# A change to a kernel

A Trainium2 kernel in raw Bass. Each change is traced through the code before it is run; then its result is given, and at the end why.

## The inputs

From the reference program:

~~~python
kernel_name = 'mk_xattn_seq_d2_seqx_r4_96f1b7'
~~~

The reference program's inputs, by name, type and shape:

~~~text
x: float32 [8, 256, 256]
ctx_1024: float32 [8, 256, 256]
L0_xattn_mmha_wq: float32 [256, 256]
L0_xattn_mmha_wq_b: float32 [256]
L0_xattn_mmha_wk: float32 [256, 256]
L0_xattn_mmha_wk_b: float32 [256]
L0_xattn_mmha_wv: float32 [256, 256]
L0_xattn_mmha_wv_b: float32 [256]
L0_xattn_mmha_wo: float32 [256, 256]
L0_xattn_mmha_wo_b: float32 [256]
L0_xattn_mha_wq: float32 [256, 256]
L0_xattn_mha_wq_b: float32 [256]
L0_xattn_mha_wk: float32 [256, 256]
L0_xattn_mha_wk_b: float32 [256]
L0_xattn_mha_wv: float32 [256, 256]
L0_xattn_mha_wv_b: float32 [256]
L0_xattn_mha_wo: float32 [256, 256]
L0_xattn_mha_wo_b: float32 [256]
L0_xattn_ln1_g: float32 [256]
L0_xattn_ln1_b: float32 [256]
L0_xattn_ln2_g: float32 [256]
L0_xattn_ln2_b: float32 [256]
L0_xattn_ln3_g: float32 [256]
L0_xattn_ln3_b: float32 [256]
L0_xattn_ffn_w1: float32 [256, 1024]
L0_xattn_ffn_b1: float32 [1024]
L0_xattn_ffn_w2: float32 [1024, 256]
L0_xattn_ffn_b2: float32 [256]
L1_xattn_sa_wq: float32 [256, 256]
L1_xattn_sa_bq: float32 [256]
L1_xattn_sa_wk: float32 [256, 256]
L1_xattn_sa_bk: float32 [256]
L1_xattn_sa_wv: float32 [256, 256]
L1_xattn_sa_bv: float32 [256]
L1_xattn_sa_wo: float32 [256, 256]
L1_xattn_sa_bo: float32 [256]
L1_xattn_ca_wq: float32 [256, 256]
L1_xattn_ca_bq: float32 [256]
L1_xattn_ca_wk: float32 [256, 256]
L1_xattn_ca_bk: float32 [256]
L1_xattn_ca_wv: float32 [256, 256]
L1_xattn_ca_bv: float32 [256]
L1_xattn_ca_wo: float32 [256, 256]
L1_xattn_ca_bo: float32 [256]
L1_xattn_ln1_g: float32 [256]
L1_xattn_ln1_b: float32 [256]
L1_xattn_ln2_g: float32 [256]
L1_xattn_ln2_b: float32 [256]
L1_xattn_ln3_g: float32 [256]
L1_xattn_ln3_b: float32 [256]
L1_xattn_router_w: float32 [256, 8]
L1_xattn_router_b: float32 [8]
L1_xattn_e_w1: float32 [8, 256, 1024]
L1_xattn_e_b1: float32 [8, 1024]
L1_xattn_e_w2: float32 [8, 1024, 256]
L1_xattn_e_b2: float32 [8, 256]
~~~

## The kernel

This version passes the check below. Parts that the changes do not touch are left out, as marked.

~~~python
from contextlib import ExitStack
import numpy as np
import concourse.bass as bass
from concourse import mybir
F32 = mybir.dt.float32
F32R = mybir.dt.float32r
BF16 = mybir.dt.bfloat16
U32 = mybir.dt.uint32
I32 = mybir.dt.int32
ALU = mybir.AluOpType
ACT = mybir.ActivationFunctionType
AX_X = mybir.AxisListType.X
P = 128
B, S, D = 8, 256, 256
H, DK = 16, 16
FF, E = 1024, 8
TILES = S // P
KC = D // P
FC = FF // P
HPC = H // KC
CALLS = 4
NCALL = CALLS * B
ALL_TILES = B * TILES
EPS = 1e-5
SCALE = DK ** -0.5
MASKED = -1e30
GROUP = 256
GT = GROUP // P
# ... lines 29 to 31 left out
SLOT_TILES = (TOP * B * S + E * (GROUP - 1)) // GROUP
assert SLOT_TILES % 2 == 1
PAIRS = SLOT_TILES // 2
# ... lines 35 to 49 left out
PRE, POST = (0, 1, FFN), (3, FINAL)
# ... lines 51 to 154 left out
def build(nc, t, out):
    with ExitStack() as ctx:
        def sb(name, shape, dt=F32):
            return ctx.enter_context(nc.sbuf_tensor(name, shape, dt))
        x_rows = nc.dram_tensor("x_rows", [P * ALL_TILES + 2 * GROUP, D], F32).ap()
        slots_x = nc.dram_tensor("slots_x", [X_TILES * GROUP, ROW], F32).ap()
        ident = sb("ident", [P, P])
        minus_half = sb("minus_half", [P, TILES])
# ... lines 163 to 171 left out
def attention_part(nc, t, x_rows, slots_x, ident, minus_half, eps, w1, w2, w1_next, w2_next, b1_expert, tile_expert, tile_source):
    with ExitStack() as ctx:
        def sb(name, shape, dt=F32):
            return ctx.enter_context(nc.sbuf_tensor(name, shape, dt))
# ... lines 176 to 179 left out
        def sem(name):
            return ctx.enter_context(nc.semaphore(name))
# ... lines 182 to 185 left out
        columns = sb("columns", [P, 3 * CALLS * KC + FC + 2 * len(PRE) * KC])
# ... lines 187 to 200 left out
        shift = {k: of_row(3 + len(POST) + i) for i, k in enumerate(POST)}
# ... lines 202 to 213 left out
        (hT_ffn, f_lo), (hidden, hidden_lo) = both_kinds(ctx, nc, "hT_ffn_final", [P, KC, S]), both_kinds(ctx, nc, "hidden", [P, FC, S])
        hT_of = dict.fromkeys((FFN, FINAL), hT_ffn)
        f_hi, hidden_hi = sb("f_hi", [P, KC, S], F32R), sb("hidden_hi", [P, FC, S], F32R)
# ... lines 217 to 223 left out
        before = sb("before", [P, P], BF16)
        ones = sb("ones", [P, P], BF16)
        logits = sb("logits", [P, TILES, E])
        index = sb("index", [P, TILES, E], U32)
# ... lines 228 to 246 left out
        both = sb("both", [P, TILES * E], BF16)
# ... lines 248 to 258 left out
        stats, mean_var, var_eps, rstd, offset = ({k: sb(f"{name}_{k}", [P, TILES] + more) for k in uses} for name, more in (("stats", [6]), ("mean_var", [2]), ("var_eps", []), ("rstd", []), ("offset", [])))
# ... lines 260 to 280 left out
        var_ready = sem("var_ready")
        rstd_ready = sem("rstd_ready")
        h_ready = sem("h_ready")
        scaled = sem("scaled")
        gained = sem("gained")
# ... lines 286 to 322 left out
        gate = sem("scatter_gate")
# ... lines 324 to 336 left out
        def bank(kind, lane, arg, j=0):
# ... lines 338 to 463 left out
        def _(pool):
# ... lines 465 to 471 left out
            def inverse_root(lane, stage):
                k = use(stage)
                pool.wait_ge(var_ready, nth("ln", lane, stage))
                other = norm_before(lane, stage)
# ... lines 476 to 512 left out
            def add_bias(lane, stage):
                if lane == 0 and stage == 0:
                    pool.wait_ge(loaded_row, 16)
                if lane == 0 and stage in loaded_bo:
                    pool.wait_ge(loaded_bo[stage], 16)
                pool.wait_ge(work_full, filled("T", lane, stage))
                pool.tensor_tensor(x[lane], x[lane], bo[stage].unsqueeze(1).to_broadcast([P, TILES, D]), ALU.add).then_inc(x_biased, 1)
            def split_rest(kind, rest, part, rest_ready, ready):
                def step(lane, c):
                    pool.wait_ge(rest_ready, nth(kind, lane, c))
                    pool.sem_inc(gate, 1)
                    pool.tensor_copy(part[1][:], rest[:]).then_inc(ready[1], 1)
                    pool.drain()
                    pool.tensor_tensor(part[2][:], rest[:], part[1][:], ALU.subtract).then_inc(ready[2], 1)
# ... lines 527 to 548 left out
        def _(pe):
# ... lines 550 to 574 left out
            def pair_products(dst, lhs, rhs, first, end):
                for m, (a, b) in enumerate(((0, 0), (1, 0), (0, 1))):
                    last = pe.matmul(dst, lhs[a], rhs[b], start=first and m == 0, stop=end and m == 2)
                return last
# ... lines 579 to 693 left out
            def turn(lane, c):
                n = CALL[c, lane]
                if n == NCALL - 1:
                    idle_at_end(lane, WARM_TURN)
                pe.wait_ge(u_ready, 2 * n + 2)
                for qt in range(TILES):
                    dst = take("turn", lane, c, qt)
                    for g in range(H // 4):
                        last = pe.transpose(dst[:, g * P:(g + 1) * P], u[:, g, qt * P:(qt + 1) * P], ident[:])
                    last.then_inc(work_full, 1)
# ... lines 704 to 747 left out
            def up(lane, j):
                if j == 0:
                    if lane == 0:
                        pe.wait_ge(w_low, FC)
                    pe.wait_ge(hT_ready, halved(lane, FFN))
                dst = take("up", lane, j)
                for m in range(2):
                    f = 2 * j + m
                    for k in range(KC):
                        last = pair_products(dst[:, m * S:(m + 1) * S], [w[:, k, f * P:(f + 1) * P] for w in (w1_hi, w1_lo)], [r[:, k, :] for r in (f_hi, f_lo)], k == 0, k == KC - 1)
                last.then_inc(work_full, 1)
            def down(lane, i):
                pe.wait_ge(hidden_ready, nth("up", lane, FC // 2 - 1))
                dst = take("down", lane, i)
                for f in range(FC):
                    last = pair_products(dst[:, 0:D], [part[:, f, i * P:(i + 1) * P] for part in (hidden_hi, hidden_lo)], [w[:, f, :] for w in (w2_hi, w2_lo)], f == 0, f == FC - 1)
                last.then_inc(work_full, 1)
# ... lines 765 to 769 left out
        def _(act):
# ... lines 771 to 802 left out
            def scale(lane, stage):
# ... lines 804 to 813 left out
            def first_part(kind, dst, bias, ready, stacked):
                def step(lane, c):
                    n = CALL[c, lane]
                    if n > 0:
                        act.wait_ge(stacked[(n - 1) % 3], STACKED * ((n - 1) // 3 + 1))
                    act.wait_ge(work_full, filled(kind, lane, c))
                    for half in range(KC):
                        last = act.activation(dst[:, half, :], bank(kind, lane, c)[:, half * S:(half + 1) * S], ACT.Identity, bias=bias[c][:, half:half + 1])
                    last.then_inc(ready, 1)
                    if kind == "q" and n < ACT_STACKS:
                        stack_q(n)
# ... lines 825 to 831 left out
            def ones_rows(i):
                act.activation(k_stack[i][PRODUCT_ROWS:SCORE_ROWS].rearrange("p h s -> p (h s)"), ident[PRODUCT_ROWS:SCORE_ROWS, 0:1].to_broadcast([SHIFT_PARTS, H * S]), ACT.Identity, bias=1.0).then_inc(ones_made, 1)
            def shift_T(lane, c):
                act.wait_ge(work_full, filled("shift", lane, c))
                act.activation(neg_max_T[0][:], bank("shift", lane, c)[0:H, 0:S], ACT.Copy).then_inc(shift_T_ready[0], 1)
            def values(lane, c):
# ... lines 838 to 842 left out
                act.sem_inc(v_ready, 1)
# ... lines 844 to 850 left out
            def out_T(lane, c):
# ... lines 852 to 856 left out
                act.sem_inc(freed("out_T", lane, c), 1)
            def up(lane, j):
                if j == 0 and lane > 0:
                    act.wait_ge(work_full, filled("down", lane - 1, TILES - 1))
                act.wait_ge(work_full, filled("up", lane, j))
                for m in range(2):
                    f = 2 * j + m
                    act.activation(hidden[:, f, :], bank("up", lane, j)[:, m * S:(m + 1) * S], ACT.Relu, bias=b1[:, f:f + 1])
                act.drain()
                act.sem_inc(freed("up", lane, j), 1)
                act.activation(hidden_hi[:, 2 * j:2 * j + 2, :], hidden[:, 2 * j:2 * j + 2, :], ACT.Copy).then_inc(hidden_high, 1)
# ... lines 868 to 872 left out
            def exps(lane, arg):
# ... lines 874 to 879 left out
                act.activation(probs_of(n, hd)[:, 0:width], s2[hd % 2][:, 0:width], ACT.Exp, scale=SCALE).then_inc(probs_ready, 1)
            def share(lane, i):
# ... lines 882 to 890 left out
        def _(dve):
            def norm(lane, stage):
# ... lines 893 to 897 left out
                other = norm_before(lane, stage)
                if other:
                    dve.wait_ge(rstd_ready, nth("ln", *other))
# ... lines 901 to 906 left out
                dve.sem_inc(var_ready, 1)
# ... lines 908 to 911 left out
            def apply_norm(lane, stage):
# ... lines 913 to 919 left out
                dve.wait_ge(rstd_ready, nth("ln", lane, stage))
# ... lines 921 to 927 left out
            def rest(kind, first, dst, bias, first_ready, ready):
                def step(lane, c):
                    if lane == 0 and c == 0 and kind == "q":
                        dve.wait_ge(loaded_columns, 16)
                    dve.wait_ge(first_ready, nth(kind, lane, c))
                    for half in range(KC):
                        dve.scalar_tensor_tensor(out=dst[:, half, :], in0=bank(kind, lane, c)[:, half * S:(half + 1) * S], scalar=bias[c][:, half:half + 1],
                                                 in1=first[:, half, :], op0=ALU.add, op1=ALU.subtract)
                    dve.drain()
                    dve.sem_inc(ready, 1)
                    dve.sem_inc(freed(kind, lane, c), 1)
                return step
            def row_max(lane, arg):
# ... lines 941 to 944 left out
                if CAUSAL[c]:
                    dve.tensor_tensor_reduce(src[:, 0:S], src[:, 0:S], mask_qk[:].rearrange("p b s -> p (b s)"), -1.0, -MASKED, ALU.add, ALU.min, neg_max[:, 1, hd:hd + 1])
                    dve.tensor_tensor_reduce(src[:, S:S + P], src[:, S:S + P], mask_qk[:, 1, :], -1.0, -MASKED, ALU.add, ALU.min, neg_max[:, 0, hd:hd + 1]).then_inc(s1_free, 1)
                else:
                    dve.tensor_reduce(neg_max[:, :, hd], src[:].rearrange("p (t s) -> p t s", t=TILES), AX_X, ALU.max, negate=True).then_inc(s1_free, 1)
                if hd == H - 1:
                    dve.drain()
                    dve.sem_inc(maxima_ready, 1)
            def rest_of_shift(lane, c):
                dve.wait_ge(shift_T_ready[0], nth("shift", lane, c))
                dve.tensor_tensor(neg_max_T[1][:], bank("shift", lane, c)[0:H, 0:S], neg_max_T[0][:], ALU.subtract).then_inc(shift_T_ready[1], 1)
                dve.drain()
                dve.sem_inc(freed("shift", lane, c), 1)
            def normalise(lane, c):
                take_o(filled("out_T", lane, c))
                for qt in range(TILES):
                    dve.wait_ge(work_full, filled("turn", lane, c, qt))
# ... lines 962 to 964 left out
                    dve.tensor_tensor(o[:, qt, :].rearrange("p (h d) -> p h d", d=DK), src[:, :, 0:DK],
                                      inv_sum[:, qt, :].unsqueeze(2).to_broadcast([P, H, DK]), ALU.mult).then_inc(freed("turn", lane, c, qt), 1)
                dve.drain()
                dve.sem_inc(o_ready, 1)
            def attended(lane, c):
                dve.wait_ge(work_full, filled("wo", lane, c))
                dve.wait_ge(x_biased, nth("bias", lane, c))
                dve.tensor_tensor(x[lane], x[lane], bank("wo", lane, c)[:].rearrange("p (t d) -> p t d", t=TILES), ALU.add).then_inc(freed("wo", lane, c), 1)
                dve.drain()
            def fed_forward(lane, i):
                dve.wait_ge(work_full, filled("down", lane, i))
                dve.wait_ge(x_biased, nth("bias", lane, FFN))
                dve.tensor_tensor(x[lane][:, i, :], x[lane][:, i, :], bank("down", lane, i)[:, 0:D], ALU.add).then_inc(x_ready, 1)
                dve.drain()
                dve.sem_inc(freed("down", lane, i), 1)
# ... lines 980 to 983 left out
            def rest_of_rows(lane, stage):
# ... lines 985 to 990 left out
                else:
# ... lines 992 to 994 left out
                    dve.sem_inc(freed("T", lane, stage), 1)
# ... lines 996 to 1003 left out
            def rest_of_hidden(lane, j):
                dve.wait_ge(hidden_high, nth("up", lane, j))
                f = slice(2 * j, 2 * j + 2)
                dve.tensor_tensor(hidden_lo[:, f, :], hidden[:, f, :], hidden_hi[:, f, :].bitcast(F32), ALU.subtract).then_inc(hidden_ready, 1)
            def choose(lane, stage):
                dve.wait_ge(work_full, filled("router", lane, stage))
                src = bank("router", lane, stage)[:, 0:TILES * E].rearrange("p (t e) -> p t e", e=E)
                dve.tensor_tensor(logits[:], src, router_b.unsqueeze(1).to_broadcast([P, TILES, E]), ALU.add).then_inc(freed("router", lane, stage), 1)
# ... lines 1012 to 1015 left out
            def pick(lane, stage):
# ... lines 1017 to 1024 left out
                dve.tensor_tensor(both[:].rearrange("p (t e) -> p t e", e=E), chosen[:, 0], chosen[:, 1], ALU.add).then_inc(both_ready, 1)
                dve.tensor_tensor(gap[:], ordered, top[:, :, 0:1].to_broadcast([P, TILES, E]), ALU.subtract).then_inc(gaps_ready, 1)
                dve.tensor_copy(x_row[lane][:, :, EXPERT], index[:, :, 0])
            def share(lane, i):
                if i == 1:
# ... lines 1030 to 1034 left out
                    dve.scalar_tensor_tensor(out=ratio[:], in0=gap[:, :, 1], scalar=-1.0, in1=total[:], op0=ALU.add, op1=ALU.mult).then_inc(gaps_ready, 1)
# ... lines 1036 to 1066 left out
            def give_slots(lane, stage):
# ... lines 1068 to 1073 left out
                dve.sem_inc(freed("rank", lane, stage), 1)
# ... lines 1075 to 1090 left out
            run({"ln": others(norm), "apply": others(apply_norm), "q": rest("q", q_part[0], q_rest, bq, q_part_ready[0], q_rest_ready), "k": rest("k", k_part[0], k_rest, bk, k_part_ready[0], k_rest_ready),
                 "max": row_max, "shift": rest_of_shift, "turn": normalise, "wo": attended, "T": rest_of_rows, "split": split, "ctx": split_context, "up": rest_of_hidden, "halve": halve, "down": fed_forward, "router": choose, "pick": pick, "rank": give_slots, "place": place, "share": share}, LAG["vector"])
            tiles_of_experts()
def moe_part(nc, t, out, x_rows, slots_x, ident, minus_half, eps, w1_first, w2_first, w1_next, w2_next, b1, tile_expert, tile_source):
    with ExitStack() as ctx:
        def sb(name, shape, dt=F32):
            return ctx.enter_context(nc.sbuf_tensor(name, shape, dt))
        def two(name, shape, dt=F32):
            return [sb(f"{name}{i}", shape, dt) for i in range(2)]
        def sem(name):
# ... lines 1101 to 1106 stand in the diff
        w2_hi, w2_lo = two("e_w2_hi", [P, FC, D], F32R), two("e_w2_lo", [P, FC, D], F32R)
        b1_e = two("e_b1_", [P, FC + 1])
        b2_e = two("e_b2_", [P, D])
        rows = two("rows", [P, GT, D])
        about = two("about", [P, GT, ROW - D])
        rows_hi, rows_lo = two("rows_hi", [P, KC, GROUP], F32R), two("rows_lo", [P, KC, GROUP], F32R)
        hidden = sb("e_hidden", [P, FC, GROUP])
        hidden_hi, hidden_lo = two("e_hidden_hi", [P, FC, GROUP], F32R), two("e_hidden_lo", [P, FC, GROUP], F32R)
        result = two("result", [P, GT, D])
        token, token_next = two("token", [P, GT], U32), two("token_next", [P, GT], U32)
        chosen = two("e_chosen", [P, GT])
        share = two("share", [P, GT])
        z = [sb(f"z{b}", [P, TILES, D]) for b in range(B)]
        stats = [sb(f"e_stats{b}", [P, TILES, 6]) for b in range(B)]
        mean_var = sb("e_mean_var", [P, ALL_TILES, 2])
        var_eps, rstd, offset = (sb(name, [P, ALL_TILES]) for name in ("e_var_eps", "e_rstd", "e_offset"))
        bank = [ctx.enter_context(nc.psum_tensor(f"moe{i}", [P, 512], F32)) for i in range(8)]
        up_bank, down_bank, turn_bank = bank[0:4], bank[4:6], bank[6:8]
        x_tiles = slots_x.rearrange("(s g p) d -> p (s g) d", p=P, g=GT)
        x_by_element = x_rows[0:P * ALL_TILES, :].rearrange("(p m) d -> p m d", p=P)
        gate = sem("gate")
        norm_loaded = sem("norm_loaded")
        w1_loaded = [sem(f"w1_loaded{i}") for i in range(2)]
        w2_loaded = [sem(f"w2_loaded{i}") for i in range(2)]
        b2_loaded = [sem(f"b2_loaded{i}") for i in range(2)]
        rows_loaded = [sem(f"rows_loaded{i}") for i in range(2)]
        about_loaded = [sem(f"about_loaded{i}") for i in range(2)]
# ... lines 1134 to 1144 left out
        b1_loaded = [sem(f"b1_loaded{i}") for i in range(2)]
        down_full = sem("down_full")
        row_data_ready = sem("row_data_ready")
        row_data_taken = sem("row_data_taken")
        result_ready = sem("result_ready")
        added = [sem(f"added{i}") for i in range(2)]
# ... lines 1151 to 1162 stand in the diff
            def expert(s):
                return sp.value_load(tile_expert[0:1, bass.ds(s, 1)], min_val=0, max_val=E - 1)
            def source(s):
                return sp.value_load(tile_source[0:1, bass.ds(s, 1)], min_val=0, max_val=E * EXPERT_TILES)
            def fetch_first(e, i):
                sp.dma_start(w1[i][:], t["expert_w1"][:, bass.ds(e * KC, KC), :]).then_inc(w1_loaded[i], 16)
            def fetch_second(e, i):
                sp.dma_start(w2[i][:], t["expert_w2"][:, bass.ds(e * FC, FC), :]).then_inc(w2_loaded[i], 16)
            def fetch_bias(e, i):
                sp.dma_start(b2_e[i][:].unsqueeze(1), t["expert_b2"][bass.ds(e, 1), :].partition_broadcast(P)).then_inc(b2_loaded[i], 16)
            def fetch_rows(at, i):
                sp.dma_start(rows[i][:], x_tiles[:, bass.ds(at * GT, GT), 0:D]).then_inc(rows_loaded[i], 16)
            def fetch_about(at, i):
                sp.dma_start(about[i][:], x_tiles[:, bass.ds(at * GT, GT), D:ROW]).then_inc(about_loaded[i], 16)
            def fetch_first_bias(e, i):
                sp.dma_start(b1_e[i][:].unsqueeze(1), b1[:, bass.ds(e, 1), :]).then_inc(b1_loaded[i], 16)
            fetch_rows(0, 0)
            sp.sem_inc(w1_loaded[1], 16)
# ... lines 1181 to 1183 left out
            sp.sem_inc(w2_loaded[1], 16)
            sp.wait_ge(w1_lo_ready, QUARTERS)
# ... lines 1186 to 1188 left out
            sp.wait_ge(w2_lo_ready, QUARTERS)
# ... lines 1190 to 1194 left out
            sp.wait_ge(row_data_ready, 1)
            fetch_about(2 * EXPERT_TILES, 0)
            sp.wait_ge(hidden_ready, QUARTERS)
            fetch_first_bias(2, 0)
            def step(n, i, e, at):
                sp.wait_ge(rows_T_full, n + 1)
                fetch_rows(at, i)
                sp.wait_ge(w1_lo_ready, (n + 1) * QUARTERS)
                fetch_first(e, i)
                sp.wait_ge(w2_lo_ready, (n + 1) * QUARTERS)
                fetch_second(e, i)
                sp.wait_ge(row_data_ready, n + 1)
# ... lines 1207 to 1226 stand in the diff
                sp.wait_ge(added[i], ADDED * (PAIRS + 2 - i))
# ... lines 1228 to 1237 stand in the diff
            def add_rows(n, i, nth):
                pool.wait_ge(row_data_ready, n + 1)
                pool.wait_ge(result_ready, n + 1)
                pool.sem_inc(gate, 1)
                pool.tensor_tensor(result[i][:], result[i][:], share[i][:].unsqueeze(2).to_broadcast([P, GT, D]), ALU.mult)
                pool.drain()
                pool.wait_ge(added[1 - i], ADDED * nth)
                pool.sem_inc(gate, 1)
                pool.tensor_copy(token[i][:], token_next[i][:]).then_inc(row_data_taken, 1)
                pool.drain()
                for m in range(GT):
                    pool.indirect_dma_start(x_rows, bass.IndirectOffsetOnAxis(ap=token[i][:, m:m + 1], axis=0), result[i][:, m, :], None, compute_op=ALU.add).then_inc(added[i], 16)
            for i in range(2):
                pool.memset(result[i][:], 0.0)
                pool.iota(token[i][:], pattern=[[1, GT]], base=P * ALL_TILES + i * GROUP, channel_multiplier=GT)
            pool.drain()
            pool.sem_inc(row_data_taken, 1)
# ... lines 1255 to 1283 stand in the diff
                pe.wait_ge(rows_loaded[i], 16 * nth)
                for k in range(KC):
                    for m in range(GT):
                        last = pe.transpose(turn_bank[i][:, k * GROUP + m * P:k * GROUP + (m + 1) * P], rows[i][:, m, k * P:(k + 1) * P], ident[:])
                last.then_inc(rows_T_full, 1)
            def pair_products(dst, lhs, rhs, first, end):
# ... lines 1290 to 1301 stand in the diff
                        for k in range(KC):
# ... lines 1303 to 1309 stand in the diff
                            pe.wait_ge(w2_lo_ready, n * QUARTERS + f // 2 + 1)
# ... lines 1311 to 1316 stand in the diff
                    pe.transpose(down_bank[1][:, 0:P], ident[:], ident[:])
# ... lines 1318 to 1333 stand in the diff
                if q == 0 and nth is not None:
                    act.wait_ge(w1_loaded[i], 16 * nth)
                cols = slice(q * 2 * P, (q + 1) * 2 * P)
                act.activation(w1_hi[i][:, :, cols], w1[i][:, :, cols], ACT.Copy).then_inc(w1_hi_ready, 1)
            def second_high(i, nth):
                if nth is not None:
                    act.wait_ge(w2_loaded[i], 16 * nth)
                for q in range(QUARTERS):
                    act.activation(w2_hi[i][:, 2 * q:2 * q + 2, :], w2[i][:, 2 * q:2 * q + 2, :], ACT.Copy).then_inc(w2_hi_ready, 1)
# ... lines 1343 to 1354 stand in the diff
                        f = 2 * q + m
                        last = act.activation(hidden[:, f, :], up_bank[q][:, m * GROUP:(m + 1) * GROUP], ACT.Gelu, bias=b1_e[i][:, f:f + 1])
                    last.then_inc(hidden_ready, 1)
                    act.drain()
                    act.activation(hidden_hi[i][:, 2 * q:2 * q + 2, :], hidden[:, 2 * q:2 * q + 2, :], ACT.Copy).then_inc(hidden_hi_ready, 1)
            for q in range(QUARTERS):
# ... lines 1361 to 1381 stand in the diff
                dve.wait_ge(w1_hi_ready, s * QUARTERS + q + 1)
                cols = slice(q * 2 * P, (q + 1) * 2 * P)
                dve.tensor_tensor(w1_lo[i][:, :, cols], w1[i][:, :, cols], w1_hi[i][:, :, cols].bitcast(F32), ALU.subtract).then_inc(w1_lo_ready, 1)
            def second_low(s, i, q):
                dve.wait_ge(w2_hi_ready, s * QUARTERS + q + 1)
                dve.tensor_tensor(w2_lo[i][:, 2 * q:2 * q + 2, :], w2[i][:, 2 * q:2 * q + 2, :], w2_hi[i][:, 2 * q:2 * q + 2, :].bitcast(F32), ALU.subtract).then_inc(w2_lo_ready, 1)
            def rows_low(n, i):
                dve.wait_ge(rows_hi_ready, n + 1)
                dve.tensor_tensor(rows_lo[i][:].rearrange("p k g -> p (k g)"), turn_bank[i][:], rows_hi[i][:].bitcast(F32).rearrange("p k g -> p (k g)"), ALU.subtract).then_inc(rows_lo_ready, 1)
            def hidden_low(n, i, q):
                dve.wait_ge(hidden_hi_ready, n * QUARTERS + q + 1)
                dve.tensor_tensor(hidden_lo[i][:, 2 * q:2 * q + 2, :], hidden[:, 2 * q:2 * q + 2, :], hidden_hi[i][:, 2 * q:2 * q + 2, :].bitcast(F32), ALU.subtract).then_inc(hidden_lo_ready, 1)
            def row_data(i, nth, loads):
                dve.wait_ge(about_loaded[i], 16 * loads)
                dve.wait_ge(b1_loaded[i], 16 * loads)
                if nth is not None:
                    dve.wait_ge(row_data_taken, nth)
                dve.tensor_copy(token_next[i][:], about[i][:, :, 0].bitcast(U32))
                dve.tensor_scalar(chosen[i][:], about[i][:, :, 1], b1_e[i][:, FC:FC + 1], 1.0, ALU.is_equal, ALU.subtract)
                dve.drain()
                dve.tensor_tensor(chosen[i][:], chosen[i][:], about[i][:, :, 2], ALU.add)
                dve.drain()
                dve.scalar_tensor_tensor(out=share[i][:], in0=chosen[i][:], scalar=-1.0, in1=chosen[i][:], op0=ALU.mult, op1=ALU.max).then_inc(row_data_ready, 1)
            def add_bias(n, i, nth):
                dve.wait_ge(b2_loaded[i], 16 * nth)
# ... lines 1407 to 1412 stand in the diff
            for q in range(QUARTERS):
                second_low(0, 0, q)
            for q in range(QUARTERS):
                first_low(1, 1, q)
                hidden_low(0, 0, q)
# ... lines 1418 to 1424 stand in the diff
                        first_low(n + 1, 1 - i, q)
                        hidden_low(n, i, q)
                    rows_low(n + 1, 1 - i)
                    for q in range(QUARTERS):
# ... lines 1429 to 1435 stand in the diff
                    dve.bn_stats(stats[b][:, m, :], z[b][:, m, :])
# ... lines 1437 to 1471 stand in the diff
PRE_NORMS = ["L0_xattn_ln1", "L0_xattn_ln2", "L0_xattn_ln3"]
POST_NORMS = ["L1_xattn_ln1", "L1_xattn_ln2"]
def packed(a):
    def by_rows(w):
        return w.reshape(-1, P, w.shape[-1]).transpose(1, 0, 2)
    def by_heads(w):
        return by_rows(w).reshape(P, KC, HPC, KC, DK).transpose(0, 1, 3, 4, 2).reshape(P, KC, D)
    def column(v):
        return v.reshape(-1, P).T
# ... lines 1481 to 1489 left out
    out["columns"] = np.concatenate([column_by_heads(a[b.format("q")]) for _, b in ATTENTION] + [column_by_heads(a[b.format("k")]) for _, b in ATTENTION]
                                    + [column(a[b.format("v")]) for _, b in ATTENTION] + [column(a["L0_xattn_ffn_b1"])]
                                    + [column(a[n + "_g"]) for n in PRE_NORMS] + [column(a[n + "_b"]) for n in PRE_NORMS], axis=1)
    out["row"] = np.concatenate([a[b.format("o")] for _, b in ATTENTION[0:2]] + [a["L0_xattn_ffn_b2"]] + [a[n + "_g"] for n in POST_NORMS] + [a[n + "_b"] for n in POST_NORMS]
                                + [a["L1_xattn_router_b"]] + [a[b.format("o")] for _, b in ATTENTION[2:4]])
    out["expert_w1"] = a["L1_xattn_e_w1"].reshape(E * KC, P, FF).transpose(1, 0, 2)
    out["expert_w2"] = a["L1_xattn_e_w2"].reshape(E * FC, P, D).transpose(1, 0, 2)
# ... lines 1497 to 1502 stand in the diff
    from concourse.bass_utils import run_bass_kernel_spmd
    nc = bacc.Bacc("TRN2", target_bir_lowering=False, num_devices=1)
    arrays, tensors = {}, {}
    for name, value in packed({name: np.asarray(value) for name, value in inputs.items()}).items():
        a = np.ascontiguousarray(value)
# ... lines 1508 to 1513 left out
~~~

## The check

Each version is built for the chip and then run in the instruction-level simulator with its race detector on. The run must end, and the outputs must be finite and agree with the reference within bounds. A version can fail by a data race, a semaphore race, a deadlock, NaN or inf, wrong values, a read of memory that it has not written, or a refusal by the build. The simulator fills memory that was never written with NaN and refuses most reads of bytes that still belong to an earlier tile.

## Change 1, to the kernel above

~~~diff
--- before.py
+++ after.py
@@ -1101,6 +1101,8 @@
             return ctx.enter_context(nc.semaphore(name))
         gain = sb("ln3_gain", [P, D])
         shift = sb("ln3_shift", [P, D])
+        columns = sb("ln3_columns", [P, 2 * KC])
+        turned = two("turned", [P, KC, TILES * P])
         w1 = [w1_first[0], w1_next[0]]
         w2 = [w2_first[0], w2_next[0]]
         w1_hi, w1_lo = two("e_w1_hi", [P, KC, FF], F32R), two("e_w1_lo", [P, KC, FF], F32R)
@@ -1151,12 +1153,17 @@
         z_loaded = [sem(f"z_loaded{b}") for b in range(B)]
         var_ready, rstd_ready, offset_ready = sem("e_var_ready"), sem("e_rstd_ready"), sem("e_offset_ready")
         normal_ready, gained = sem("normal_ready"), sem("e_gained")
+        z_turned, z_scaled, z_back = sem("z_turned"), sem("z_scaled"), sem("z_back")
         y_ready = sem("y_ready")
         y_out = sem("y_out")
         QUARTERS = FC // 2
         ADDED = 16 * GT
         last_tile = SLOT_TILES - 1
-        GAIN_BY_DVE = (3, 6)
+        LOOPED = PAIRS - 1
+        TURNED = (2, 4)
+        GAIN_BY_POOL = (0, 1, 3, 5, 6)
+        ENDED = (0, 1, 3, 2, 5, 4, 6, 7)
+        GROUPS = ((0,), (1,), (2, 3), (4, 5), (6, 7))
         block = ctx.enter_context(nc.Block())
         @block.sync
         def _(sp):
@@ -1207,20 +1214,24 @@
                 fetch_about(at, i)
                 sp.wait_ge(hidden_ready, (n + 1) * QUARTERS)
                 fetch_first_bias(e, i)
-            with sp.Fori(0, PAIRS) as j:
+            with sp.Fori(0, LOOPED) as j:
                 for i in (1, 0):
                     n = j * 2 + 2 - i
                     e, next_e, at = expert(n + 2), expert(n + 1), source(n + 2)
                     step(n, i, e, at)
                     sp.wait_ge(result_ready, n)
                     fetch_bias(next_e, 1 - i)
+            last_e = expert(last_tile)
+            sp.wait_ge(result_ready, last_tile - 1)
+            fetch_bias(last_e, 0)
+            sp.dma_start(columns[:], t["end_columns"]).then_inc(norm_loaded, 16)
             for i in range(2):
-                sp.wait_ge(w1_loaded[i], 16 * (PAIRS + 1))
-                sp.wait_ge(w2_loaded[i], 16 * (PAIRS + 1))
-                sp.wait_ge(b2_loaded[i], 16 * (PAIRS + 1))
-                sp.wait_ge(rows_loaded[i], 16 * (PAIRS + 2 - i))
-                sp.wait_ge(about_loaded[i], 16 * (PAIRS + 2 - i))
-                sp.wait_ge(b1_loaded[i], 16 * (PAIRS + 2 - i))
+                sp.wait_ge(w1_loaded[i], 16 * PAIRS)
+                sp.wait_ge(w2_loaded[i], 16 * PAIRS)
+                sp.wait_ge(b2_loaded[i], 16 * (PAIRS + 1 - i))
+                sp.wait_ge(rows_loaded[i], 16 * (PAIRS + 1 - i))
+                sp.wait_ge(about_loaded[i], 16 * (PAIRS + 1 - i))
+                sp.wait_ge(b1_loaded[i], 16 * (PAIRS + 1 - i))
             sp.dma_start(gain[:], t["end_gain"].partition_broadcast(P)).then_inc(norm_loaded, 16)
             sp.dma_start(shift[:], t["end_shift"].partition_broadcast(P)).then_inc(norm_loaded, 16)
             for i in range(2):
@@ -1228,10 +1239,10 @@
             for b in range(B):
                 sp.dma_start(z[b][:], x_by_element[:, b * TILES:(b + 1) * TILES, :]).then_inc(z_loaded[b], 16)
             out_rows = out.rearrange("b (t p) d -> p (b t) d", p=P)
-            for b in range(B):
-                sp.wait_ge(y_ready, b + 1)
+            for b in ENDED:
+                sp.wait_ge(y_ready, ENDED.index(b) + 1)
                 sp.dma_start(out_rows[:, b * TILES:(b + 1) * TILES, :], z[b][:]).then_inc(y_out, 16)
-            sp.wait_ge(norm_loaded, 16 * 2)
+            sp.wait_ge(norm_loaded, 16 * 3)
             sp.wait_ge(y_out, 16 * B)
         @block.gpsimd
         def _(pool):
@@ -1255,29 +1266,41 @@
             for i in range(2):
                 for m in range(GT):
                     pool.indirect_dma_start(x_rows, bass.IndirectOffsetOnAxis(ap=token[i][:, m:m + 1], axis=0), result[i][:, m, :], None).then_inc(added[i], 16)
-            with pool.Fori(0, PAIRS) as j:
+            with pool.Fori(0, LOOPED) as j:
                 for i in (1, 0):
                     n = j * 2 + 2 - i
                     add_rows(n - 1, 1 - i, j + 2 - i)
-            add_rows(last_tile, 0, PAIRS + 1)
-            def inverse_root(pair):
-                both = slice(pair * 2 * TILES, (pair + 1) * 2 * TILES)
-                pool.wait_ge(var_ready, pair + 1)
-                pool.tensor_tensor(rstd[:, both], var_eps[:, both], minus_half[:, 0:1].to_broadcast([P, 2 * TILES]), ALU.pow).then_inc(rstd_ready, 1)
+            add_rows(last_tile - 2, 0, PAIRS)
+            add_rows(last_tile - 1, 1, PAIRS + 1)
+            pool.wait_ge(row_data_ready, last_tile + 1)
+            pool.wait_ge(added[1], ADDED * (PAIRS + 1))
+            pool.sem_inc(gate, 1)
+            pool.tensor_copy(token[0][:], token_next[0][:]).then_inc(row_data_taken, 1)
+            pool.drain()
+            for m in range(GT):
+                pool.wait_ge(result_ready, last_tile + 1 + m)
+                pool.sem_inc(gate, 1)
+                pool.tensor_tensor(result[0][:, m, :], result[0][:, m, :], share[0][:, m:m + 1].to_broadcast([P, D]), ALU.mult)
+                pool.drain()
+                pool.indirect_dma_start(x_rows, bass.IndirectOffsetOnAxis(ap=token[0][:, m:m + 1], axis=0), result[0][:, m, :], None, compute_op=ALU.add).then_inc(added[0], 16)
+            def inverse_root(g):
+                some = slice(GROUPS[g][0] * TILES, (GROUPS[g][-1] + 1) * TILES)
+                pool.wait_ge(var_ready, g + 1)
+                pool.tensor_tensor(rstd[:, some], var_eps[:, some], minus_half[:, 0:1].to_broadcast([P, len(GROUPS[g]) * TILES]), ALU.pow).then_inc(rstd_ready, 1)
             def gain_of(b):
                 pool.wait_ge(normal_ready, b + 1)
                 pool.tensor_tensor(z[b][:], z[b][:], gain[:].unsqueeze(1).to_broadcast([P, TILES, D]), ALU.mult).then_inc(gained, 1)
-            pool.wait_ge(norm_loaded, 16 * 2)
+            pool.wait_ge(norm_loaded, 16 * 3)
             inverse_root(0)
             inverse_root(1)
             gain_of(0)
             inverse_root(2)
             gain_of(1)
             inverse_root(3)
-            gain_of(2)
-            for b in range(3, B):
-                if b not in GAIN_BY_DVE:
-                    gain_of(b)
+            gain_of(3)
+            inverse_root(4)
+            gain_of(5)
+            gain_of(6)
         @block.tensor
         def _(pe):
             def turn(n, i, nth):
@@ -1290,12 +1313,12 @@
                 for m, (a, b) in enumerate(((0, 0), (1, 0), (0, 1))):
                     last = pe.matmul(dst, lhs[a], rhs[b], start=first and m == 0, stop=end and m == 2)
                 return last
-            def up(n, i, quarters=range(QUARTERS)):
+            def up(n, i, quarters=range(QUARTERS), first=False):
                 if quarters[0] == 0:
                     pe.wait_ge(rows_lo_ready, n + 1)
                 for q in quarters:
                     pe.wait_ge(w1_lo_ready, n * QUARTERS + q + 1)
-                    if not isinstance(n, int):
+                    if not first:
                         pe.wait_ge(hidden_ready, (n - 1) * QUARTERS + q + 1)
                     for m in range(2):
                         f = 2 * q + m
@@ -1303,7 +1326,7 @@
                             last = pair_products(up_bank[q][:, m * GROUP:(m + 1) * GROUP], [w[i][:, k, f * P:(f + 1) * P] for w in (w1_hi, w1_lo)],
                                                  [r[i][:, k, :] for r in (rows_hi, rows_lo)], k == 0, k == KC - 1)
                     last.then_inc(up_full, 1)
-            def down(n, i):
+            def down(n, i, apart=False):
                 for m in range(GT):
                     for f in range(FC):
                         if m == 0 and f % 2 == 0:
@@ -1311,6 +1334,8 @@
                             pe.wait_ge(hidden_lo_ready, n * QUARTERS + f // 2 + 1)
                         last = pair_products(down_bank[i][:, m * D:(m + 1) * D], [h[i][:, f, m * P:(m + 1) * P] for h in (hidden_hi, hidden_lo)],
                                              [w[i][:, f, :] for w in (w2_hi, w2_lo)], f == 0, f == FC - 1)
+                    if apart and m < GT - 1:
+                        last.then_inc(down_full, 1)
                 last.then_inc(down_full, 1)
             def idle(turns):
                 for _ in range(turns):
@@ -1318,16 +1343,37 @@
             idle(WARM_ROWS)
             turn(0, 0, 1)
             idle(WARM_HALVES)
-            up(0, 0, range(0, 2))
+            up(0, 0, range(0, 2), first=True)
             turn(1, 1, 1)
-            up(0, 0, range(2, QUARTERS))
-            with pe.Fori(0, PAIRS) as j:
+            up(0, 0, range(2, QUARTERS), first=True)
+            with pe.Fori(0, LOOPED) as j:
                 for i in (1, 0):
                     n = j * 2 + 2 - i
                     up(n, i)
                     turn(n + 1, 1 - i, j + 2)
                     down(n - 1, 1 - i)
-            down(last_tile, 0)
+            up(last_tile - 1, 1)
+            turn(last_tile, 0, PAIRS + 1)
+            down(last_tile - 2, 0)
+            down(last_tile - 1, 1)
+            up(last_tile, 0)
+            down(last_tile, 0, apart=True)
+            def turn_rows(u):
+                b = TURNED[u]
+                pe.wait_ge(normal_ready, b + 1)
+                for k in range(KC):
+                    for m in range(TILES):
+                        last = pe.transpose(up_bank[u][:, k * TILES * P + m * P:k * TILES * P + (m + 1) * P], z[b][:, m, k * P:(k + 1) * P], ident[:])
+                last.then_inc(z_turned, 1)
+            def turn_back(u):
+                pe.wait_ge(z_scaled, u + 1)
+                for m in range(TILES):
+                    for k in range(KC):
+                        last = pe.transpose(turn_bank[u][:, m * D + k * P:m * D + (k + 1) * P], turned[u][:, k, m * P:(m + 1) * P], ident[:])
+                last.then_inc(z_back, 1)
+            for u in range(len(TURNED)):
+                turn_rows(u)
+                turn_back(u)
         @block.scalar
         def _(act):
             def first_high(i, nth, q):
@@ -1343,12 +1389,13 @@
             def rows_high(n, i):
                 act.wait_ge(rows_T_full, n + 1)
                 act.activation(rows_hi[i][:].rearrange("p k g -> p (k g)"), turn_bank[i][:], ACT.Copy).then_inc(rows_hi_ready, 1)
-            def step(n, i, nth, quarters=range(QUARTERS)):
+            def step(n, i, nth, quarters=range(QUARTERS), first=False):
                 if quarters[0] == 0:
                     act.wait_ge(b1_loaded[i], 16 * nth)
                 for q in quarters:
-                    first_high(1 - i, nth, q)
-                    if not isinstance(n, int):
+                    if n is not last_tile:
+                        first_high(1 - i, nth, q)
+                    if not first:
                         act.wait_ge(hidden_lo_ready, (n - 1) * QUARTERS + q + 1)
                     act.wait_ge(up_full, n * QUARTERS + q + 1)
                     for m in range(2):
@@ -1361,21 +1408,41 @@
                 first_high(0, None, q)
             rows_high(0, 0)
             second_high(0, None)
-            step(0, 0, 1, range(0, 2))
+            step(0, 0, 1, range(0, 2), first=True)
             rows_high(1, 1)
-            step(0, 0, 1, range(2, QUARTERS))
-            with act.Fori(0, PAIRS) as j:
+            step(0, 0, 1, range(2, QUARTERS), first=True)
+            with act.Fori(0, LOOPED) as j:
                 for i in (1, 0):
                     n = j * 2 + 2 - i
                     step(n, i, j + 2 - i)
                     rows_high(n + 1, 1 - i)
                     second_high(i, j + 1)
-            for b in range(B):
-                act.wait_ge(offset_ready, b // 2 + 1)
+            step(last_tile - 1, 1, PAIRS)
+            rows_high(last_tile, 0)
+            second_high(1, PAIRS)
+            act.wait_ge(down_full, last_tile - 1)
+            second_high(0, PAIRS)
+            step(last_tile, 0, PAIRS + 1)
+            def normal(b):
+                act.wait_ge(offset_ready, [b in group for group in GROUPS].index(True) + 1)
                 for m in range(TILES):
                     at = b * TILES + m
                     last = act.activation(z[b][:, m, :], z[b][:, m, :], ACT.Identity, scale=rstd[:, at:at + 1], bias=offset[:, at:at + 1])
                 last.then_inc(normal_ready, 1)
+            def scale_turned(u):
+                act.wait_ge(z_turned, u + 1)
+                for k in range(KC):
+                    last = act.activation(turned[u][:, k, :], up_bank[u][:, k * TILES * P:(k + 1) * TILES * P], ACT.Identity, scale=columns[:, k:k + 1], bias=columns[:, KC + k:KC + k + 1])
+                last.then_inc(z_scaled, 1)
+            act.wait_ge(norm_loaded, 16 * 3)
+            for b in range(4):
+                normal(b)
+            scale_turned(0)
+            for b in range(4, 6):
+                normal(b)
+            scale_turned(1)
+            for b in range(6, B):
+                normal(b)
         @block.vector
         def _(dve):
             def first_low(s, i, q):
@@ -1407,6 +1474,12 @@
                 dve.wait_ge(added[i], ADDED * nth)
                 dve.wait_ge(down_full, n + 1)
                 dve.tensor_tensor(result[i][:], down_bank[i][:].rearrange("p (g d) -> p g d", g=GT), b2_e[i][:].unsqueeze(1).to_broadcast([P, GT, D]), ALU.add).then_inc(result_ready, 1)
+            def add_bias_apart():
+                dve.wait_ge(b2_loaded[0], 16 * (PAIRS + 1))
+                dve.wait_ge(added[0], ADDED * (PAIRS + 1))
+                for m in range(GT):
+                    dve.wait_ge(down_full, last_tile + 1 + m)
+                    dve.tensor_tensor(result[0][:, m, :], down_bank[0][:, m * D:(m + 1) * D], b2_e[0][:], ALU.add).then_inc(result_ready, 1)
             for q in range(QUARTERS):
                 first_low(0, 0, q)
             rows_low(0, 0)
@@ -1418,7 +1491,7 @@
                 if q == 1:
                     rows_low(1, 1)
             row_data(0, None, 1)
-            with dve.Fori(0, PAIRS) as j:
+            with dve.Fori(0, LOOPED) as j:
                 for i in (1, 0):
                     n = j * 2 + 2 - i
                     for q in range(QUARTERS):
@@ -1429,7 +1502,21 @@
                         second_low(n, i, q)
                     row_data(i, n, j + 2 - i)
                     add_bias(n - 1, 1 - i, j + 1)
-            add_bias(last_tile, 0, PAIRS + 1)
+            for q in range(QUARTERS):
+                first_low(last_tile, 0, q)
+                hidden_low(last_tile - 1, 1, q)
+            rows_low(last_tile, 0)
+            for q in range(QUARTERS):
+                second_low(last_tile - 1, 1, q)
+            row_data(1, last_tile - 1, PAIRS)
+            add_bias(last_tile - 2, 0, PAIRS)
+            for q in range(QUARTERS):
+                second_low(last_tile, 0, q)
+            row_data(0, last_tile, PAIRS + 1)
+            add_bias(last_tile - 1, 1, PAIRS)
+            for q in range(QUARTERS):
+                hidden_low(last_tile, 0, q)
+            add_bias_apart()
             def moments(b):
                 dve.wait_ge(z_loaded[b], 16)
                 for m in range(TILES):
@@ -1437,35 +1524,41 @@
                 dve.drain()
                 for m in range(TILES):
                     dve.bn_aggr(mean_var[:, b * TILES + m, :], stats[b][:, m, :])
-            def variances(pair):
-                both = slice(pair * 2 * TILES, (pair + 1) * 2 * TILES)
-                moments(2 * pair)
-                moments(2 * pair + 1)
-                dve.drain()
-                dve.tensor_scalar(var_eps[:, both], mean_var[:, both, 1], EPS, None, ALU.add).then_inc(var_ready, 1)
-            def offset_of(pair):
-                both = slice(pair * 2 * TILES, (pair + 1) * 2 * TILES)
-                dve.wait_ge(rstd_ready, pair + 1)
-                dve.scalar_tensor_tensor(out=offset[:, both], in0=mean_var[:, both, 0], scalar=-1.0, in1=rstd[:, both], op0=ALU.mult, op1=ALU.mult).then_inc(offset_ready, 1)
+            def variances(g):
+                some = slice(GROUPS[g][0] * TILES, (GROUPS[g][-1] + 1) * TILES)
+                for b in GROUPS[g]:
+                    moments(b)
+                dve.drain()
+                dve.tensor_scalar(var_eps[:, some], mean_var[:, some, 1], EPS, None, ALU.add).then_inc(var_ready, 1)
+            def offset_of(g):
+                some = slice(GROUPS[g][0] * TILES, (GROUPS[g][-1] + 1) * TILES)
+                dve.wait_ge(rstd_ready, g + 1)
+                dve.scalar_tensor_tensor(out=offset[:, some], in0=mean_var[:, some, 0], scalar=-1.0, in1=rstd[:, some], op0=ALU.mult, op1=ALU.mult).then_inc(offset_ready, 1)
             def gain_of(b):
                 dve.wait_ge(normal_ready, b + 1)
                 dve.tensor_tensor(z[b][:], z[b][:], gain[:].unsqueeze(1).to_broadcast([P, TILES, D]), ALU.mult)
                 dve.drain()
             def shift_of(b):
-                if b in GAIN_BY_DVE:
+                if b in GAIN_BY_POOL:
+                    dve.wait_ge(gained, GAIN_BY_POOL.index(b) + 1)
+                else:
                     gain_of(b)
+                dve.tensor_tensor(z[b][:], z[b][:], shift[:].unsqueeze(1).to_broadcast([P, TILES, D]), ALU.add).then_inc(y_ready, 1)
+            def take_back(u):
+                dve.wait_ge(z_back, u + 1)
+                dve.tensor_copy(z[TURNED[u]][:].rearrange("p t d -> p (t d)"), turn_bank[u][:]).then_inc(y_ready, 1)
+            dve.wait_ge(norm_loaded, 16 * 3)
+            for g in range(len(GROUPS)):
+                variances(g)
+                if g > 0:
+                    offset_of(g - 1)
+            shift_of(0)
+            offset_of(len(GROUPS) - 1)
+            for b in ENDED[1:]:
+                if b in TURNED:
+                    take_back(TURNED.index(b))
                 else:
-                    dve.wait_ge(gained, b + 1 - sum(other < b for other in GAIN_BY_DVE))
-                dve.tensor_tensor(z[b][:], z[b][:], shift[:].unsqueeze(1).to_broadcast([P, TILES, D]), ALU.add).then_inc(y_ready, 1)
-            dve.wait_ge(norm_loaded, 16 * 2)
-            for pair in range(B // 2):
-                variances(pair)
-                if pair > 0:
-                    offset_of(pair - 1)
-            shift_of(0)
-            offset_of(B // 2 - 1)
-            for b in range(1, B):
-                shift_of(b)
+                    shift_of(b)
 _OUT = ((B, S, D), "float32")
 ATTENTION = [("L0_xattn_mmha_w{}", "L0_xattn_mmha_w{}_b"), ("L0_xattn_mha_w{}", "L0_xattn_mha_w{}_b"),
              ("L1_xattn_sa_w{}", "L1_xattn_sa_b{}"), ("L1_xattn_ca_w{}", "L1_xattn_ca_b{}")]
@@ -1497,6 +1590,7 @@
     out["expert_b1"] = a["L1_xattn_e_b1"].reshape(E, FC, P).transpose(2, 0, 1)
     out["expert_b2"] = a["L1_xattn_e_b2"]
     out["end_gain"], out["end_shift"] = a["L1_xattn_ln3_g"], a["L1_xattn_ln3_b"]
+    out["end_columns"] = np.concatenate([column(a["L1_xattn_ln3_g"]), column(a["L1_xattn_ln3_b"])], axis=1)
     return out
 def kernel(**inputs):
     from concourse import bacc
~~~

### Trace

1. Hunks in order.
- Allocations: adds `columns` [P,4], `turned0/1` [P,2,256], and semaphores `z_turned`, `z_scaled`, `z_back`. Constants are `LOOPED`, `TURNED`, `GAIN_BY_POOL`, `ENDED`, `GROUPS`.
- SP: the loop runs `LOOPED` trips, then adds `fetch_bias(last_e, 0)` and the `columns` DMA. Final waits and output order change.
- Pool: the loop is shorter and tiles 20, 21, 22 are peeled. Tile 22 is split by `m`, and the roots go by `GROUPS`.
- PE: flag `first`, `down(..., apart=True)` with an extra `down_full` increment, peeled tiles, `turn_rows`/`turn_back` on `up_bank[u]` and `turn_bank[u]`.
- ACT: peeled tiles, a wait on `down_full`, `normal`, `scale_turned`.
- DVE: `add_bias_apart`, peeled tiles, grouped variances, `take_back`.
- Host: `end_columns`.

2. Numbers. `TOP` is on an unseen line; with 2, `SLOT_TILES` = 6136//256 = 23, so PAIRS = 11, last_tile = 22, LOOPED = 10. The four `up_bank` entries indexed by q give QUARTERS = 4, FC = 8. The loops cover n = 1..20; tiles 21 (i=1) and 22 (i=0) are peeled. The relations below hold for any PAIRS.

3. SP counts. Does each final wait match? w1: buffer 1 gets the manual 16 plus ten loads = 11 units. Buffer 0 gets tile 2 plus tiles 4..22 = 11. `16 * PAIRS` matches. b2: buffer 0 has tile 0, ten in the loop and `last_e` = 12; buffer 1 has 11, matching `PAIRS + 1 - i`. rows, about, b1: buffer 0 has 2+10 = 12, buffer 1 has 1+10 = 11. The prologue's fetches are partly unseen, but they agree with the old totals. `fetch_bias(last_e, 0)` overwrites b2_e[0] after `result_ready >= 21`, which is tile 20's reader done. The counts are consistent.

4. Pool. Tile 20 uses `added[1] >= 11` units: dummy plus tiles 1..19 = 11. Tile 21 uses `added[0] >= 12`: dummy plus tiles 0..20 = 12. Tile 22 waits for `added[1] >= 12`. The overwrite of token[0] is covered, since tile 20's DMAs were waited for in `add_rows(21)`. `row_data(0, 22, 12)` waits `row_data_taken >= 22`: the initial one plus tiles 0..20, so tile 20's share was already consumed. Final SP waits are 13 and 12 units, matching 1+12 and 1+11. In the tile 22 split, DVE writes result[0][:,1] while a DMA reads result[0][:,0]; those bytes are disjoint.

5. Peeled ACT/PE/DVE order: can any wait never be met? PE runs up(21), turn(22), down(20), down(21), up(22), down(22). ACT runs step(21) with first_high(0), rows_high(22), second_high(1), then waits `down_full >= 21`, supplied by down(20), whose inputs come from n = 20 in the loop. DVE runs first_low(22)/hidden_low(21), rows_low(22), second_low(21), row_data(21), add_bias(20), second_low(22), row_data(22), add_bias(21), hidden_low(22). up(22) needs `rows_lo_ready` 23 and `hidden_ready` 21*4+q+1, both produced independently of it. `n is not last_tile` is false only for the same object, passed as `last_tile`. No cycle appears.

6. Overwrites in the tail. w2_hi[0] for tile 22 against down(20): closed by `act.wait_ge(down_full, last_tile - 1)`. hidden_lo[0] against down(20): add_bias(20) waited for `down_full` 21. down_bank[0] for tile 22 against add_bias(20): PE waits `hidden_lo_ready` for tile 22, which DVE increments after that read.

7. The split last down. PE runs m = 0 into `down_bank[i][:, 0:256]`, then `if apart and m < GT - 1: last.then_inc(down_full, 1)`, bringing `down_full` from 22 to 23. With no wait in between (the waits are only under `m == 0`), PE issues m = 1, 24 matmuls into `down_bank[0][:, 256:512]`. DVE in `add_bias_apart` waits `down_full >= last_tile + 1 + m` = 23 for m = 0 and reads `down_bank[0][:, 0:256]`. Each bank is [P,512] fp32 = 2048 B, exactly one PSUM bank, so both halves lie in the same bank on all four quadrants.

8. Does anything hold DVE back until m = 1 finishes? Its other waits are `b2_loaded[0]`, loaded after tile 20's result, and `added[0] >= ADDED * 12`, tile 20's scatter. Neither depends on PE's second half. Does anything hold PE back? No wait stands between the two m groups. So DVE's read for m = 0 and PE's writes for m = 1 are unordered, and overlap is nearly forced when DVE is idle at that point. The Trainium skill's PSUM page says that a TensorE write and a VectorE read of one bank and quadrant at once raise `PSUM_COLLISION`, even on disjoint columns, and that guarding must go by bank, not by address. The old code incremented `down_full` only once both halves were complete, so this access pair is new. Elsewhere the printed code separates readers of a bank too: `rows_low` waits for `rows_hi_ready`. This suspicion stays open and becomes a finding.

9. Values of that split: m = 1's start clears only written-bits; m = 0's data remains, so a byte-level view gives correct numbers.

10. The ending. turn_rows(0) writes up_bank[0] after `normal_ready >= 3`; ACT's Gelu read of it precedes `normal` in ACT's in-order queue. The turn_bank[0] and turn_bank[1] readers finished before `rows_lo_ready` 23, waited in up(22). Transposing z[b] block (m,k) to column k*256+m*128, scaling per partition with columns[:,k] and columns[:,2+k], and transposing back to m*256+k*128 restores the layout. `column(v)[p,k] = v[k*128+p]` matches. `take_back` overwrites z after `z_back`, so PE's reads are over. PE writes to up_bank[1] do not meet ACT's read of up_bank[0], a different bank.

11. Norm schedule. Pool runs roots 0, 1, gain 0, root 2, gain 1, root 3, gain 3, root 4, gain 5, 6. DVE's offset(2) needs root 2, which needs normal(0), which needs offset_ready 1: met. offset(4) needs root 4 after gain 3, which needs offset_ready 3: met. `gained` indices 1..5 fit tiles 0, 1, 3, 5, 6; tile 7 gets DVE's gain. `norm_loaded` reaches 48 from three DMAs and all waits ask for 48. `y_ready` follows ENDED and reaches 8.

12. Space. The growth is 4096+16 B. The visible tensors of this part sum to about 178 KiB against 208 KiB, so it fits.

13. Weighing. Counts, cycle freedom, layout and space all close. The one fault is the bank shared by PE's second half and DVE's first-half read at tile 22, met on practically every schedule, before the end phase. A race check that treats bank sharing as a conflict should stop there. The remaining doubt is whether disjoint columns are judged by bytes only. The forecast is a PSUM bank conflict.

Verdict before the run: it fails with a data race (chance of passing: 27 in 100).

### Result

The version failed with a data race.

~~~text
PsumBankConflict: PSUM bank conflict (core 0): DVE READ(moe4) and the earlier PE WRITE(moe4) both use PSUM bank 4, partitions 0-31, and nothing orders them: the earlier instruction is PE instruction #7938 and engine DVE is only synchronized with PE instructions through #7919.
Prior Instruction I-17206 :  PE Matmult out=[dt.float32@moe4_set+256:[[512, 128], [1, 256]]] in=[dt.float32r@e_w2_hi0_set+1536:[[2048, 128], [1, 256]], dt.float32r@e_hidden_hi0_set+1664:[[2048, 128], [1, 128]]] start_tensor_calc=False stop_tensor_calc=False tile_size=(128, 128) tile_position=(0, 0) 
Current Instruction I-17752 : DVE TensorTensor wait:S[down_full]>=23 out=[dt.float32@result0_set:[[512, 128], [1, 256]]] in=[dt.float32@moe4_set:[[512, 128], [1, 256]], dt.float32@e_b2_0_set:[[256, 128], [1, 256]]] op=AluOpType.add  update:S[result_ready]++1
~~~

## Trying a fix

Steps 7 and 8 found this: the DVE read of `moe4` columns 0-255 at `down_full>=23` meets the unordered PE write at `moe4_set+256`, the `m = 1` half. The halves need separate banks; moving the second to `down_bank[1]` keeps the split, which another wait would serialise.

~~~diff
--- before.py
+++ after.py
@@ -1333,5 +1333,5 @@
                             pe.wait_ge(w2_lo_ready, n * QUARTERS + f // 2 + 1)
                             pe.wait_ge(hidden_lo_ready, n * QUARTERS + f // 2 + 1)
-                        last = pair_products(down_bank[i][:, m * D:(m + 1) * D], [h[i][:, f, m * P:(m + 1) * P] for h in (hidden_hi, hidden_lo)],
+                        last = pair_products(down_bank[m if apart else i][:, m * D:(m + 1) * D], [h[i][:, f, m * P:(m + 1) * P] for h in (hidden_hi, hidden_lo)],
                                              [w[i][:, f, :] for w in (w2_hi, w2_lo)], f == 0, f == FC - 1)
                     if apart and m < GT - 1:
@@ -1480,5 +1480,5 @@
                 for m in range(GT):
                     dve.wait_ge(down_full, last_tile + 1 + m)
-                    dve.tensor_tensor(result[0][:, m, :], down_bank[0][:, m * D:(m + 1) * D], b2_e[0][:], ALU.add).then_inc(result_ready, 1)
+                    dve.tensor_tensor(result[0][:, m, :], down_bank[m][:, m * D:(m + 1) * D], b2_e[0][:], ALU.add).then_inc(result_ready, 1)
             for q in range(QUARTERS):
                 first_low(0, 0, q)
~~~

At 23 PE has finished with bank 4 and writes only `down_bank[1]`. Tile 21's reader of that bank, `add_bias(last_tile - 1, 1, PAIRS)`, precedes `hidden_low(last_tile, 0, q)` on DVE, whose count PE awaits before either half. Counts and space stay unchanged. The later turns use other banks with their readers ordered. The remaining risk is a second fault in the rewritten ending that the early stop hid. Chance of passing: 88 in 100.

The patched version passed the check.

The patched version passed, so under the simulator the faults feared in the rewritten ending did not show; it was not run on a chip. The patch cures the fault: DVE reads `down_bank[0]` while PE may write only `down_bank[1]`. No wait was added and the early `down_full` increment stays, so the split is kept. Each half now takes half of a bank.

## Why change 1 failed

The deciding rule is in the message and in the Trainium skill's PSUM page: two engines in one bank and quadrant collide even at disjoint columns. Before the change, `down` incremented `down_full` only after both halves, so no DVE read began while PE still wrote that bank. By that page, if the two accesses overlap on a chip, the run ends with error 1004 and the read mostly gets wrong data; this was not run on a chip.

The trace in hindsight. The forecast was right, and steps 7 and 8, which decided it, hold. Step 2 took `TOP` = 2 from a left-out line; the wait on 23 in the message bears out last_tile = 22, and the 2048 stride of `e_w2_hi0` bears out FC = 8. The result settles the doubt of step 13: the checker judges by bank and partitions, not by bytes. The pass of the patched version supports steps 3 to 6 and 10 to 12 as far as the simulator goes.

To carry over. When a semaphore increment is moved up so that a reader can start on half of a PSUM tile, check whether the remaining matmuls still write the same 2 KiB bank in a 32-partition quadrant that the reader also touches. Disjoint columns do not separate two engines.
